# A change to a kernel

A Trainium2 kernel in raw Bass. Each change is traced through the code before it is run; then its result is given, and at the end why.

## The inputs

From the reference program:

~~~python
kernel_name = 'mk_adaln_d1_jaxref_r8_41a9a2'
_drawn_inputs = setup_inputs
def setup_inputs(seed: int=0):
    np.random.seed(seed)
    _w = jnp.asarray
    def _L0_attn_setup():
        import jax, jax.numpy as jnp
        import numpy as np
        NUM_HEADS = 16
        key = jax.random.key(seed)
        k1, k2, k3 = jax.random.split(key, 3)
        B, S, H = (2, 256, 256)
        x = jax.random.normal(k1, (B, S, H), dtype=jnp.float32)
        lim_qkv = (6.0 / (H + 3 * H)) ** 0.5
        lim_out = (6.0 / (H + H)) ** 0.5
        Wqkv = jax.random.uniform(k2, (3 * H, H), jnp.float32, -lim_qkv, lim_qkv)
        bqkv = jnp.zeros((3 * H,), jnp.float32)
        Wout = jax.random.uniform(k3, (H, H), jnp.float32, -lim_out, lim_out)
        bout = jnp.zeros((H,), jnp.float32)
        return {'x': x, 'Wqkv': Wqkv, 'bqkv': bqkv, 'Wout': Wout, 'bout': bout}
    _L0_attn_in = _L0_attn_setup()
    def _L0_ffn_setup():
        import jax, jax.numpy as jnp
        import numpy as np
        E, H, I = (8, 256, 512)
        TOP_K = 1
        B, S = (1, 256)
        key = jax.random.key(seed)
        ks = jax.random.split(key, 7)
        std = 0.02
        return {'hidden_states': jax.random.normal(ks[0], (B, S, H), dtype=jnp.float32), 'router_w': jax.random.normal(ks[1], (E, H), dtype=jnp.float32) * std, 'gate_up_proj': jax.random.normal(ks[2], (E, H, 2 * I), dtype=jnp.float32) * std, 'down_proj': jax.random.normal(ks[3], (E, I, H), dtype=jnp.float32) * std, 'shared_gate_w': jax.random.normal(ks[4], (H, I), dtype=jnp.float32) * std, 'shared_up_w': jax.random.normal(ks[5], (H, I), dtype=jnp.float32) * std, 'shared_down_w': jax.random.normal(ks[6], (I, H), dtype=jnp.float32) * std}
    _L0_ffn_in = _L0_ffn_setup()
    _L0_c = _w((lambda *s: np.random.randn(*s).astype(np.float32) * 0.05)(4, 256))
    _L0_wmod = _w((lambda *s: np.random.randn(*s).astype(np.float32) * 0.05)(256, 6 * 256) * 256 ** (-0.5))
    _d = {'L0_attn_x': _L0_attn_in['x'], 'L0_attn_Wqkv': _L0_attn_in['Wqkv'], 'L0_attn_bqkv': _L0_attn_in['bqkv'], 'L0_attn_Wout': _L0_attn_in['Wout'], 'L0_attn_bout': _L0_attn_in['bout'], 'L0_ffn_router_w': _L0_ffn_in['router_w'], 'L0_ffn_gate_up_proj': _L0_ffn_in['gate_up_proj'], 'L0_ffn_down_proj': _L0_ffn_in['down_proj'], 'L0_ffn_shared_gate_w': _L0_ffn_in['shared_gate_w'], 'L0_ffn_shared_up_w': _L0_ffn_in['shared_up_w'], 'L0_ffn_shared_down_w': _L0_ffn_in['shared_down_w'], 'L0_c': _L0_c, 'L0_wmod': _L0_wmod}
    _x0 = _d['L0_attn_x']
    _d['L0_attn_x'] = jax.random.normal(jax.random.fold_in(jax.random.key(seed), 1), (4, 512, 256), dtype=_x0.dtype)
    del _x0
    return _d
def setup_inputs(seed=0):
    import zlib
    import numpy as np
    out = dict(_drawn_inputs(seed))
    spreads = {'L0_attn_bqkv': (0.0, 0.309), 'L0_attn_bout': (0.0, 0.332)}
    factors = {'L0_ffn_router_w': 8.0,
     'L0_ffn_gate_up_proj': 8.0,
     'L0_ffn_down_proj': 8.0,
     'L0_ffn_shared_gate_w': 8.0,
     'L0_ffn_shared_up_w': 8.0,
     'L0_ffn_shared_down_w': 8.0}
    for name, (base, spread) in spreads.items():
        noise = np.random.default_rng([zlib.crc32(name.encode()), seed]).standard_normal(out[name].shape)
        drawn = base * np.exp(spread * noise) if base else spread * noise
        out[name] = jnp.asarray(drawn.astype(out[name].dtype))
    for name, factor in factors.items():
        out[name] = (out[name] * factor).astype(out[name].dtype)
    return out
~~~

## The kernel

This version passes the check below. Parts that the changes do not touch are left out, as marked.

~~~python
import numpy as np
import concourse.bass as bass
from concourse import mybir
from contextlib import ExitStack
F32, F16, BF16, I32 = mybir.dt.float32, mybir.dt.float16, mybir.dt.bfloat16, mybir.dt.int32
U32 = mybir.dt.uint32
ALU = mybir.AluOpType
ACT = mybir.ActivationFunctionType
AX = mybir.AxisListType
P = 128
B, S, H = 4, 512, 256
NH, HD = 16, 16
E, I = 8, 512
TT = S // P
NT = B * TT
KC = H // P
FC = I // P
RT = NT + E - 1
# ... lines 19 to 22 left out
ROW = 520
OOB = 1 << 20
NEG = -1e30
# ... lines 26 to 38 left out
def key_units():
    return [(0, i, 1) for i in range(4)] + [(1, i, 1) for i in range(4)] + [(2, 0, 2), (2, 2, 2), (3, 0, 4)]
# ... lines 41 to 50 stand in the diff
    ctx = ExitStack()
    with ctx:
        def sb(name, shape, dt=F32):
            return ctx.enter_context(nc.sbuf_tensor(name, shape, dt))
        def sem(name):
            return ctx.enter_context(nc.semaphore(name))
        qk_d = nc.dram_tensor("qk_d", [2, 4, H, S], F16).ap()
# ... lines 58 to 60 left out
        xs_d = nc.dram_tensor("xs_d", [RT * P, ROW // 2], U32).ap()
        W = sb("W", [P, (E + 1) * WX], F16)
        x_sb = sb("x_sb", [P, NT, H])
        row = sb("row", [P, NT, ROW], F16)
# ... lines 65 to 69 left out
        ident = sb("ident", [P, P])
        ident16 = sb("ident16", [P, P], F16)
        identb = sb("identb", [P, P], BF16)
        maskb = sb("maskb", [P, P], BF16)
# ... lines 74 to 83 left out
        sac = sb("sac", [P, KC, B])
# ... lines 85 to 110 left out
        base = sb("base", [P, E])
        posf = sb("posf", [P, NT, E])
        posr = sb("posr", [P, NT])
        pos_i = sb("pos_i", [P, NT], I32)
# ... lines 115 to 119 left out
        fill = fillb[:, :]
# ... lines 121 to 126 left out
        wq16 = early(2 * KC * 3 * H, F16).rearrange("p (s k n) -> p s k n", s=2, k=KC)
        xn = early(TT * H).rearrange("p (t n) -> p t n", t=TT)
        h1 = early(2 * KC * S, F16).rearrange("p (s k n) -> p s k n", s=2, k=KC)
# ... lines 130 to 132 left out
        qk16 = early(4 * 2 * S, F16).rearrange("p (a c n) -> p a c n", a=4, c=2)
        qs, ks, v1 = [], [], []
        for _ in range(2):
# ... lines 136 to 142 left out
        bc = early(2 * 3 * H).rearrange("p (r n) -> p r n", r=2)
        o1 = early(TT * H).rearrange("p (t n) -> p t n", t=TT)
        h2f = o1
# ... lines 146 to 161 left out
        yo = ffn[:, 9 * I:10 * I].rearrange("p (r n) -> p r n", r=2)
# ... lines 163 to 165 left out
        bank = [ctx.enter_context(nc.psum_tensor(f"bank{i}", [P, 512], F32)) for i in range(8)]
        S0, S1, T0, T1, T2, OTb, M0, M1 = bank
        SB, TB, MB = [S0, S1], [T0, T1, T2], [M0, M1]
        s_const = sem("s_const")
# ... lines 170 to 179 left out
        s_zero = sem("s_zero")
# ... lines 181 to 184 left out
        s_gbb = sem("s_gbb")
# ... lines 186 to 192 left out
        s_h32 = sem("s_h32")
        s_h1l = sem("s_h1l")
        s_qkv = sem("s_qkv")
        s_qh = sem("s_qh")
        s_q32 = sem("s_q32")
# ... lines 198 to 204 stand in the diff
        s_mt = sem("s_mt")
        s_neg = sem("s_neg")
        s_ngw = sem("s_ngw")
        s_ng = [[sem(f"s_ng{r}_{f}") for f in range(2)] for r in range(2)]
# ... lines 209 to 219 left out
        s_x2 = sem("s_x2")
        s_mv2 = sem("s_mv2")
        s_rstd2 = sem("s_rstd2")
        s_hm = sem("s_hm")
        s_h2 = sem("s_h2")
        s_rh = sem("s_rh")
        s_rl = sem("s_rl")
# ... lines 227 to 243 left out
        s_ye = sem("s_ye")
        s_x3 = sem("s_x3")
        s_out = sem("s_out")
        s_fill = sem("s_fill")
        s_oh = sem("s_oh")
        s_rank = sem("s_rank")
        s_pos = sem("s_pos")
# ... lines 251 to 253 left out
        s_srow = sem("s_srow")
        s_sct = sem("s_sct")
# ... lines 256 to 267 left out
        s_rye = sem("s_rye")
        s_add = sem("s_add")
# ... lines 270 to 275 stand in the diff
                    "attn": (s_atl, KC * c + k + 1), "turn": (s_h32, KC * c + k + 1),
                    "out": (s_x2, TT * c + 2 * (k + 1)), "qk": (s_q32, 4 * c + k + 1),
                    "h2": ((s_hta, s_htd)[k % 2], c + 1), "route": (s_lg, c + 1)}[job]
# ... lines 279 to 289 left out
        def _(sp):
            sp.dma_start(x_sb[:, 0:TT, :], x[0].rearrange("(t p) n -> p t n", p=P)).then_inc(s_x[0], 16)
# ... lines 292 to 299 left out
            sp.dma_start(wo_s, woutT.rearrange("(k p) n -> p k n", p=P)).then_inc(s_wo, 16)
            sp.dma_start(rw_s[:, :, :], rwT.rearrange("(k p) n -> p k n", p=P)).then_inc(s_wo, 16)
# ... lines 302 to 318 stand in the diff
                for par in range(2):
                    for a, parts in enumerate(((0, 0, 1), (2, 3, 2))):
                        for j, part in enumerate(parts):
                            src = qk_d[r, part].rearrange("(h two d) n -> two d h n", two=2, d=HD)[par]
                            q0 = 64 * par + HD * j
                            dst = ks[r] if a else qs[r][:, :, par]
                            sp.dma_start(dst[q0:q0 + HD, hp], src[:, hp]).then_inc(s_stk[r][f], 16)
            def mod_rows(b):
                r = b % 2
                if b >= 2:
                    sp.wait_ge(s_rl, TT * (b - 1))
                sp.dma_start(bc[:, r, :], mod_d[b, 0:3 * H].partition_broadcast(P)).then_inc(s_bc[r], 16)
# ... lines 331 to 339 left out
            def expert_load(n):
# ... lines 341 to 345 left out
                dst = stage[:, n % 3, :]
                s = s_eld[n % 3]
                if e == E:
                    if u < 2:
                        sp.dma_start(dst[:, 0:I], sgw[u * P:(u + 1) * P, :]).then_inc(s, 16)
                        sp.dma_start(dst[:, I:2 * I], suw[u * P:(u + 1) * P, :]).then_inc(s, 16)
                    else:
                        sp.dma_start(dst.rearrange("p (f n) -> p f n", f=FC),
                                     sdw.rearrange("(f p) n -> p f n", p=P)).then_inc(s, 32)
                elif u < 2:
# ... lines 356 to 370 stand in the diff
            for b in range(-1, B):
                if b >= 0:
                    maxima_out(b, 1)
                    maxima(b, 1)
# ... lines 375 to 388 stand in the diff
            sp.dma_start(gbb[:, :, :], mod_d[:, 3 * H:4 * H].partition_broadcast(P)).then_inc(s_gbb, 16)
            for b in range(B):
                while loaded < min(NU, 12 + 5 * (b + 1) + 3):
                    expert_load(loaded)
                    loaded += 1
                sp.wait_ge(s_x3, TT * (b + 1))
                sp.dma_start(out[b].rearrange("(t p) n -> p t n", p=P),
                             x_sb[:, TT * b:TT * (b + 1), :]).then_inc(s_out, 16)
            for r in range(RT):
                if r == 0:
                    sp.wait_ge(s_sct, 16 * NT)
# ... lines 400 to 404 left out
                sp.dma_start(row[:, r % NT, :].bitcast(U32), xs_d[P * r:P * (r + 1), :]).then_inc(s_ld[r % NT], 16)
        @block.gpsimd
        def _(po):
            g = nc.gpsimd
            n_po = [0]
            def link(ins):
                n_po[0] += 1
                ins.then_inc(s_po, 1)
                po.wait_ge(s_po, n_po[0])
            link(g.memset(ident[:, :], 0.0))
            link(g.affine_select(out=ident[:, :], in_=ident[:, :], compare_op=ALU.not_equal, fill=1.0,
                                 base=0, pattern=[[-1, P]], channel_multiplier=1))
            g.tensor_copy(ident16[:, :], ident[:, :])
            g.memset(neghalf[:, :], -0.5).then_inc(s_const, 1)
            po.wait_ge(s_const, 1)
# ... lines 420 to 439 stand in the diff
                g.memset(onesE[:, :], 1.0)
                link(g.memset(tri16[:, :], 1.0))
                g.affine_select(out=tri16[:, :], in_=tri16[:, :], compare_op=ALU.is_ge, fill=0.0,
                                base=-1, pattern=[[1, P]], channel_multiplier=-1)
                g.iota(iw_i[:, :], pattern=[[-1, E]], base=E, channel_multiplier=0)
                g.iota(ij_i[:, :], pattern=[[P, NT]], base=0, channel_multiplier=0)
                link(g.iota(it_i[:, :], pattern=[[1, RT]], base=0, channel_multiplier=0))
                g.tensor_copy(iw[:, :], iw_i[:, :])
                g.tensor_copy(ij[:, :], ij_i[:, :])
                g.tensor_copy(it[:, :], it_i[:, :])
                g.iota(row32[:, :, 257].bitcast(I32), pattern=[[P, NT]], base=0, channel_multiplier=1)
                g.iota(row32[:, :, 258].bitcast(I32), pattern=[[1, B], [0, TT]], base=0, channel_multiplier=0)
                link(g.memset(row32[:, :, 259], 0.0))
            def rstd(ve, mv, rs, b, ready, done):
                c = slice(TT * b, TT * (b + 1))
                po.wait_ge(ready, b + 1)
                link(g.tensor_scalar(ve[:, c], mv[:, c, 1], EPS, 0.0, ALU.add, ALU.add))
                g.tensor_tensor(rs[:, c], ve[:, c], neghalf[:, :], ALU.pow).then_inc(done, 1)
            def h_low(b, k):
                po.wait_ge(s_h32, KC * b + k + 1)
                if b and k == 0:
                    po.wait_ge(s_qkv, 6 * b)
# ... lines 462 to 469 stand in the diff
                po.wait_ge(s_bc[b % 2], 16 * (b // 2 + 1))
                po.wait_ge(s_xn, TT * (b + 1))
                if b == 0:
                    po.wait_ge(s_bias, 48)
                link(g.tensor_tensor(bga, boutb, bc[:, b % 2, 0:H], ALU.mult))
                for t in range(TT):
                    i = g.tensor_tensor(x_sb[:, TT * b + t], x_sb[:, TT * b + t], bga, ALU.add)
                link(i)
                g.tensor_copy(ve1[0:1, 0:1], ve1[0:1, 0:1]).then_inc(s_xb, 1)
            def mask(G, j):
                po.wait_ge(s_exp, UNITS * G + CUM[j])
# ... lines 481 to 501 stand in the diff
                        mask(NG * b + n // UNITS, CUM.index(n % UNITS + 1))
                    for job, c, k in side_jobs(b, n):
                        if job == "stats1":
                            rstd(ve1, mv1, rs1, c, s_mv, s_rstd)
                        elif job == "turn":
                            h_low(c, k)
                        elif job == "qk":
                            qk_low(c, k)
# ... lines 510 to 534 stand in the diff
                    po.wait_ge(s_u, FC * B)
                if r >= GR:
                    po.wait_ge(s_rye, r - GR + 1)
                g.indirect_dma_start(gbr[r % GR], None, gb_d,
                                     bass.IndirectOffsetOnAxis(ap=row32[:, r % NT, 258:259].bitcast(U32), axis=0)
# ... lines 540 to 542 left out
            po.wait_ge(s_out, 16 * B)
            for r in range(RT):
                po.wait_ge(s_rye, r + 1)
                g.indirect_dma_start(out.rearrange("b s n -> (b s) n"),
                                     bass.IndirectOffsetOnAxis(ap=row32[:, r % NT, 257:258].bitcast(U32), axis=0),
                                     ry[r % YR], None, bounds_check=B * S - 1, oob_is_err=False,
                                     compute_op=ALU.add).then_inc(s_add, 16)
# ... lines 550 to 553 left out
        def _(ac):
            a = nc.scalar
            ac.wait_ge(s_c, 16)
            a.activation(cs[:, 1], cs[:, 0], ACT.Silu).then_inc(s_sc, 1)
            ac.wait_ge(s_wq, 16)
            a.activation(wq16[:, 0], wq_s, ACT.Copy, scale=WS).then_inc(s_wh, 1)
            def other_high():
                ac.wait_ge(s_wo, 32)
                a.activation(wo16[:, 0], wo_s, ACT.Copy, scale=WS).then_inc(s_wh, 1)
                a.activation(rw16[:, 0], rw_s[:, :, :], ACT.Copy, scale=WS).then_inc(s_wh, 1)
            def h_parts(b, k):
                ac.wait_ge(s_xt, KC * b + k + 1)
                if b == 0 and k == 0:
                    ac.wait_ge(s_col, 1)
                if b and k == 0:
# ... lines 569 to 587 stand in the diff
                G, n = N // UNITS, N % UNITS
                j, i, m = KU[n]
                w = S - P * j
                ac.wait_ge(s_st, N + 1)
                if i == 0 and G:
                    ac.wait_ge(s_pv, 4 * (G - 1) + j + 1)
# ... lines 594 to 596 left out
            def outs(G):
                ac.wait_ge(s_pv, 4 * G + 4)
                if G >= 2:
                    ac.wait_ge(s_rt, G - 1)
                a.activation(OTs[:, G % 2], OTb[:, :], ACT.Copy).then_inc(s_ote, 1)
            def attn_high(b, k):
                ac.wait_ge(s_at, KC * b + k + 1)
# ... lines 604 to 609 stand in the diff
                             side_bank("h2", b, 0)[:, :].bitcast(F16).rearrange("p (k n) -> p k n", k=KC),
                             ACT.Copy).then_inc(s_hta, 1)
            def split_high(n):
                e, u = unit_list[n]
# ... lines 614 to 620 stand in the diff
                    ac.wait_ge(s_pv, 16 * B)
                elif n == 18:
                    ac.wait_ge(s_o, NT)
                elif n == 24:
                    ac.wait_ge(s_rl, NT)
                c = place(e) + STEP * u
                a.activation(W[:, c:c + STEP], stage[:, n % 3, :],
                             ACT.Copy, scale=WS).then_inc(s_eh, 1)
# ... lines 629 to 633 left out
            for b in range(-1, B):
                for n in range(BU):
# ... lines 636 to 640 left out
                    for job, c, k in side_jobs(b, n):
                        if job == "turn":
                            h_parts(c, k)
                        elif job == "qk":
# ... lines 645 to 650 stand in the diff
                        for u in early_splits(b, n // UNITS):
                            split_high(u)
            outs(NG * B - 1)
            def hidden_high(n):
                ac.wait_ge(s_hid, n + 1)
                if n >= FC and n % FC == 0:
                    ac.wait_ge(s_y, TT * (n // FC))
                a.activation(hT[:, 0, n % FC], hid[:, n % 2], ACT.Copy).then_inc(s_hh, 1)
            split = 12
            for n in range(NT):
                ac.wait_ge(s_g, n + 1)
                if n >= 2:
                    ac.wait_ge(s_hid, n - 1)
                a.activation(g32[:, n % 2], [S0, M0][n % 2][:, :], ACT.Silu,
                             scale=1.0 / WS).then_inc(s_silu, 1)
                if n:
                    hidden_high(n - 1)
# ... lines 668 to 679 stand in the diff
            def routed_high(r):
                ac.wait_ge(s_rht, r + 1)
                if r >= 2:
                    ac.wait_ge(s_ry, r - 1)
                a.activation(rhT[:, r % 2, 0].rearrange("p f n -> p (f n)"), T1[:, :],
                             ACT.Copy).then_inc(s_rhh, 1)
            for r in range(RT + 1):
                if r:
                    routed_high(r - 1)
                if r < RT:
                    ac.wait_ge(s_rg, r + 1)
                    if r >= 2:
                        ac.wait_ge(s_rhid, r - 1)
# ... lines 693 to 695 left out
        def _(ve):
            v = nc.vector
            n_dv = [0]
            def link(ins):
                n_dv[0] += 1
                ins.then_inc(s_dv, 1)
                ve.wait_ge(s_dv, n_dv[0])
# ... lines 703 to 710 left out
            def norm1(b):
# ... lines 712 to 715 left out
                for t in range(TT):
                    n = TT * b + t
                    v.tensor_scalar(xn[:, t], x_sb[:, n], mv1[:, n, 0:1], rs1[:, n:n + 1],
# ... lines 719 to 726 stand in the diff
                    dst = v1[b % 2][:, NH * 17 * t:NH * 17 * (t + 1)].rearrange("p (h d) -> p h d", d=17)
                    src = M1[:, H * (t % 2):H * (t % 2 + 1)].rearrange("p (h d) -> p h d", d=HD)
                    v.scalar_tensor_tensor(dst[:, :, 0:HD], src, 1.0 / WS,
                                           bvb.rearrange("p (h d) -> p h d", d=HD),
                                           ALU.mult, ALU.add).then_inc(s_v, 1)
# ... lines 732 to 779 left out
            def normalise(G):
# ... lines 781 to 788 left out
                dst = an.rearrange("p t (h two d) -> p two t h d", two=2, d=HD)[:, par, :, hp0:hp0 + 4]
# ... lines 790 to 797 left out
            def residual(b, k):
                for t in (2 * k, 2 * k + 1):
# ... lines 800 to 802 left out
                    if t == 0:
                        ve.wait_ge(s_xb, b + 1)
                        if b:
                            ve.wait_ge(s_rl, TT * b)
                    link(v.scalar_tensor_tensor(o1[:, t], side_bank("out", b, k)[:, H * (t % 2):H * (t % 2 + 1)],
                                                1.0 / WS, bc[:, b % 2, 0:H], ALU.mult, ALU.mult))
                    v.tensor_tensor(x_sb[:, n], x_sb[:, n], o1[:, t], ALU.add).then_inc(s_x2, 1)
            def stats2(b):
                ve.wait_ge(s_x2, TT * (b + 1))
# ... lines 812 to 817 left out
            def scale2(b, t):
                n = TT * b + t
                ve.wait_ge(s_mv2, b + 1)
# ... lines 821 to 826 stand in the diff
                              side_bank("h2", b, 1)[:, :].bitcast(F16).rearrange("p (k n) -> p k n", k=KC)
# ... lines 828 to 833 left out
            def split_low(n):
                e, u = unit_list[n]
                ve.wait_ge(s_eh, n + 1)
                c = place(e) + STEP * u
# ... lines 838 to 847 stand in the diff
                for n in range(BU):
# ... lines 849 to 853 left out
                    for job, c, k in side_jobs(b, n):
# ... lines 855 to 862 left out
                        elif job == "attn":
                            attn_low(c, k)
                        elif job == "out":
                            residual(c, k)
                        elif job == "stats2":
# ... lines 868 to 873 stand in the diff
                            logits(c)
# ... lines 875 to 886 left out
            def hidden_low(n):
# ... lines 888 to 891 left out
                v.tensor_tensor(hT[:, 1, n % FC], hid[:, n % 2], hT[:, 0, n % FC], ALU.subtract).then_inc(s_hl, 1)
            def shared_out(b):
# ... lines 894 to 908 stand in the diff
                                     ALU.is_equal))
# ... lines 910 to 938 left out
            for n in range(NT):
# ... lines 940 to 948 left out
                if n == 1:
                    residual(B - 1, 0)
                    residual(B - 1, 1)
# ... lines 952 to 965 stand in the diff
            def rows_in(r):
# ... lines 967 to 970 left out
            def routed_low(r):
                ve.wait_ge(s_rhh, r + 1)
                v.tensor_tensor(rhT[:, r % 2, 1].rearrange("p f n -> p (f n)"), T1[:, :],
                                rhT[:, r % 2, 0].rearrange("p f n -> p (f n)"), ALU.subtract).then_inc(s_rhl, 1)
# ... lines 975 to 998 left out
        def _(pe):
            t_ = nc.tensor
            def split_mm(outp, pairs, **kw):
                prods = [p for (ah, al, bh, bl) in pairs for p in ((ah, bh), (ah, bl), (al, bh))]
                for n, (l, r) in enumerate(prods):
                    i = t_.matmul(outp, l, r, start=(n == 0), stop=(n == len(prods) - 1), **kw)
                return i
# ... lines 1006 to 1020 left out
            last_job = []
            def take_bank(job, c, k):
                if last_job:
                    pe.wait_ge(*released(*last_job[-1]))
                last_job.append((job, c, k))
# ... lines 1026 to 1038 stand in the diff
                    sl = slice(P * t, P * (t + 1))
                    i = split_mm(M1[:, H * (t % 2):H * (t % 2 + 1)],
                                 [(h1[:, 0, k, sl], h1[:, 1, k, sl], wq16[:, 0, k, 2 * H:3 * H],
                                   wq16[:, 1, k, 2 * H:3 * H]) for k in range(KC)])
                i.then_inc(s_qkv, 1)
            def scores(N):
                b, gr = N // BU, N % BU // UNITS
                t, i0, m = QU[N % UNITS]
                r = b % 2
                par, hp0 = group_heads(gr)
# ... lines 1049 to 1056 stand in the diff
                bk = SB[N % 2]
                for i in range(m):
                    hp = hp0 + i0 + i
                    t_.matmul(bk[:, w * i:w * (i + 1)], qs[r][0:P - 2, hp, par, P * t:w],
                              ks[r][0:P - 2, hp, 0:w], start=(i == 0), stop=False, skip_group_check=True)
# ... lines 1062 to 1064 left out
            def max_turn(b, f):
                pe.wait_ge(s_mx, BU * b + BU // 2 * (f + 1))
                t_.transpose(M1[0:32, 0:P], mx[:, b % 2, f], ident[:, :]).then_inc(s_mt, 1)
# ... lines 1068 to 1124 left out
            def h2_turn(b, part):
                pe.wait_ge(s_rl, TT * (b + 1))
                o = side_bank("h2", b, part)[:, :].bitcast(F16)
                for k in range(KC):
                    for t in range(TT):
                        q = t_.transpose(o[:, S * k + P * t:S * k + P * (t + 1)],
                                         row[:, TT * b + t, H * part + P * k:H * part + P * (k + 1)],
                                         ident16[:, :])
                q.then_inc(s_ht, 1)
            def router(b):
                pe.wait_ge(s_hta, b + 1)
                pe.wait_ge(s_htd, b + 1)
                for t in range(TT):
                    sl = slice(S * b + P * t, S * b + P * (t + 1))
                    q = split_mm(side_bank("route", b, 0)[:, E * t:E * (t + 1)],
                                 [(h2T[:, 0, k, sl], h2T[:, 1, k, sl], rw16[:, 0, k], rw16[:, 1, k])
                                  for k in range(KC)])
                q.then_inc(s_r, 1)
# ... lines 1143 to 1153 stand in the diff
                    G = NG * b + n // UNITS
                    if b >= 0:
# ... lines 1156 to 1193 left out
            def shared_up(n):
# ... lines 1195 to 1200 left out
                if n == 1:
                    pe.wait_ge(s_nrm, NG * B)
                    pe.wait_ge(*released(*last_job[-1]))
# ... lines 1204 to 1209 left out
            def shared_down(b):
                pe.wait_ge(s_hl, FC * (b + 1))
                for t, bk in enumerate((T0, T1, T2, OTb)):
                    if b:
                        pe.wait_ge(s_ye, TT * (b - 1) + t + 1)
                    elif t == 0:
                        pe.wait_ge(s_lg, B)
                        pe.wait_ge(s_htd, B)
                        pe.wait_ge(s_hta, B)
                    sl = slice(P * t, P * (t + 1))
                    split_mm(bk[:, 0:H], [(hT[:, 0, f, sl], hT[:, 1, f, sl], we(E, 0, f, 0, H, True),
                                           we(E, 1, f, 0, H, True)) for f in range(FC)]).then_inc(s_y, 1)
            def ranks():
                pe.wait_ge(s_oh, 1)
                pe.wait_ge(s_ye, TT)
# ... lines 1225 to 1235 left out
            for n in range(NT):
# ... lines 1237 to 1239 left out
                    attn_turn(B - 1, 0)
                    attn_turn(B - 1, 1)
# ... lines 1242 to 1257 stand in the diff
                pe.wait_ge(s_ld[r % NT], 16 * (r // NT + 1))
                if r:
                    pe.wait_ge(s_rxe, r)
                else:
                    pe.wait_ge(s_ye, NT)
# ... lines 1263 to 1312 left out
def kernel(L0_attn_x, L0_attn_Wqkv, L0_attn_bqkv, L0_attn_Wout, L0_attn_bout, L0_ffn_router_w,
# ... lines 1314 to 1325 left out
    for name in _INS:
        a = np.ascontiguousarray(given[name])
        arrays["in_" + name] = a
        args.append(nc.dram_tensor("in_" + name, a.shape, mybir.dt.from_np(a.dtype), kind="ExternalInput").ap())
    args.append(nc.dram_tensor("out_0", (B, S, H), F32, kind="ExternalOutput").ap())
# ... lines 1331 to 1333 left out
~~~

## The check

Each version is built for the chip and then run in the instruction-level simulator with its race detector on. The run must end, and the outputs must be finite and agree with the reference within bounds. A version can fail by a data race, a semaphore race, a deadlock, NaN or inf, wrong values, a read of memory that it has not written, or a refusal by the build. The simulator fills memory that was never written with NaN and refuses most reads of bytes that still belong to an earlier tile. The race detector takes semaphore waits and drains, with what follows from them, as order. Queue order serves between TensorE's matmuls and transposes, except in the row-tile case below; on another engine it does not order a compute instruction's write after an earlier compute instruction's read, whatever the distance. It also counts as data races, when nothing orders them, two engines on one PSUM bank and 32-partition quadrant, reads included; two matmuls from different row tiles of one tiling mode into one bank and quadrant; and two Pool instructions in which different Q7 cores both read or both write the same 16 partitions, the cores being counted from each operand's start partition. A wait on an engine's compute instruction covers its earlier compute instructions. Most reads of SBUF or PSUM bytes last written under another tensor's name are refused, padding included.

## Change 1, to the kernel above

~~~diff
--- before.py
+++ after.py
@@ -41,10 +41,11 @@
 SIDE = [(1, "max", 0, 1), (4, "v", 1, 0), (5, "stats1", 2, 0), (6, "v", 1, 1),
         (9, "attn", -1, 0), (10, "norm1", 2, 0), (11, "attn", -1, 1),
         (14, "turn", 2, 0), (16, "turn", 2, 1), (19, "out", -1, 0), (21, "out", -1, 1),
-        (22, "stats2", -1, 0), (24, "qk", 2, 0), (25, "scale2", -1, 0), (26, "qk", 2, 1),
-        (27, "scale2", -1, 1), (28, "qk", 2, 2), (29, "scale2", -1, 2), (30, "qk", 2, 3),
-        (31, "scale2", -1, 3), (32, "max", 1, 0), (35, "bias", 0, 0), (38, "h2", -1, 0),
-        (40, "h2", -1, 1), (42, "route", -1, 0)]
+        (22, "stats2", -1, 0), (23, "qk", 2, 0), (25, "scale2", -1, 0), (25, "qk", 2, 1), (26, "max", 1, 0),
+        (27, "scale2", -1, 1), (28, "parts2", -1, 0), (29, "scale2", -1, 2), (29, "qk", 2, 2),
+        (30, "parts2", -1, 1), (31, "scale2", -1, 3), (31, "qk", 2, 3), (33, "parts2", -1, 2),
+        (35, "parts2", -1, 3), (36, "bias", 0, 0), (38, "h2", -1, 0), (40, "h2", -1, 1),
+        (42, "route", -1, 0)]
 def side_jobs(b, n):
     return [(job, b + d, part) for at, job, d, part in SIDE if at == n and 0 <= b + d < B]
 def build(nc, x, wqkvT, bqkv, bqkc, woutT, bout, rwT, gup, down, sgw, suw, sdw, cT, wmod, out):
@@ -198,7 +199,7 @@
         s_ql = sem("s_ql")
         s_v = sem("s_v")
         s_xb = sem("s_xb")
-        s_qkw = [sem(f"s_qkw{r}") for r in range(2)]
+        s_qkw = [[sem(f"s_qkw{r}_{f}") for f in range(2)] for r in range(2)]
         s_stk = [[sem(f"s_stk{r}_{f}") for f in range(2)] for r in range(2)]
         s_s1 = sem("s_s1")
         s_mx = sem("s_mx")
@@ -270,6 +271,9 @@
         QU, KU = query_units(), key_units()
         def side_bank(job, c, k):
             tail = {"attn": [T0, T1], "out": [T2, OTb], "h2": [T0, T1], "route": [T2]}
+            head = {"turn": [M1, M0], "qk": [M1, M0, S0, S1]}
+            if c == 0 and job in head:
+                return head[job][k]
             return tail[job][k] if c == B - 1 and job in tail else M1
         def released(job, c, k):
             return {"max": (s_neg, 2 * c + k + 1), "v": (s_v, TT * c + 2 * (k + 1)),
@@ -302,17 +306,16 @@
             for b in range(1, B):
                 sp.dma_start(x_sb[:, TT * b:TT * (b + 1), :],
                              x[b].rearrange("(t p) n -> p t n", p=P)).then_inc(s_x[b], 16)
-            def qk_out(b):
+            def qk_out(b, f):
                 r = b % 2
-                sp.wait_ge(s_ql, 4 * (b + 1))
-                sp.dma_start(qk_d[r].rearrange("a (c p) n -> p (a c) n", p=P),
-                             qk16.rearrange("p a c n -> p (a c) n")).then_inc(s_qkw[r], 16)
+                sp.wait_ge(s_ql, 4 * b + 2 * (f + 1))
+                sp.dma_start(qk_d[r, :, P * f:P * (f + 1)].rearrange("a p n -> p a n"),
+                             qk16[:, :, f]).then_inc(s_qkw[r][f], 16)
             def stacks(b, f):
                 r = b % 2
-                sp.wait_ge(s_qkw[r], 16 * (b // 2 + 1))
+                sp.wait_ge(s_qkw[r][f], 16 * (b // 2 + 1))
                 if b == 0 and f == 0:
                     sp.wait_ge(s_zero, 1)
-                    sp.wait_ge(s_const, 2)
                 if b >= 2:
                     sp.wait_ge(s_st, BU * (b - 2) + BU // 2 * (f + 1))
                 hp = slice(4 * f, 4 * f + 4)
@@ -356,15 +359,16 @@
                     sp.dma_start(dst, gu_v[e, u]).then_inc(s, 32)
                 else:
                     sp.dma_start(dst.rearrange("p (f n) -> p f n", f=FC), dn_v[e]).then_inc(s, 32)
-            qk_out(0)
+            qk_out(0, 0)
             stacks(0, 0)
+            qk_out(0, 1)
             stacks(0, 1)
             sp.wait_ge(s_m4, 1)
             sp.dma_start(mod_d[:, :], m4[:, :]).then_inc(s_md, 16)
             sp.dma_start(gb_d[:, :], m4[:, 3 * H:4 * H]).then_inc(s_md, 16)
             sp.wait_ge(s_md, 32)
             mod_rows(0)
-            sp.wait_ge(s_const, 4)
+            sp.wait_ge(s_const, 3)
             sp.dma_start(xs_d.rearrange("(n p) w -> p n w", p=P),
                          fill.bitcast(U32).unsqueeze(1).to_broadcast([P, RT, ROW // 2])).then_inc(s_fill, 16)
             loaded = 0
@@ -375,14 +379,15 @@
                 while loaded < {-1: 0, 0: 3, 1: 3, 2: 6, 3: 15}[b]:
                     expert_load(loaded)
                     loaded += 1
-                if b + 2 < B:
-                    qk_out(b + 2)
-                    stacks(b + 2, 0)
                 if b + 1 < B:
                     maxima_out(b + 1, 0)
                     maxima(b + 1, 0)
-                    if b >= 0:
-                        mod_rows(b + 1)
+                if b + 2 < B:
+                    qk_out(b + 2, 0)
+                    stacks(b + 2, 0)
+                    qk_out(b + 2, 1)
+                if 0 < b + 1 < B:
+                    mod_rows(b + 1)
                 if b + 2 < B:
                     stacks(b + 2, 1)
             sp.wait_ge(s_xb, B)
@@ -420,20 +425,9 @@
             def constants():
                 link(g.tensor_copy(identb[:, :], ident[:, :]))
                 link(g.memset(maskb[:, :], 0.0))
-                link(g.affine_select(out=maskb[:, :], in_=maskb[:, :], compare_op=ALU.is_ge, fill=NEG,
-                                     base=0, pattern=[[-1, P]], channel_multiplier=1))
-                for r in range(2):
-                    for p0 in (32, 96):
-                        i = g.memset(ks[r][p0:p0 + 32], 1.0)
-                        if (r, p0) != (1, 96):
-                            link(i)
-                i.then_inc(s_const, 1)
+                g.affine_select(out=maskb[:, :], in_=maskb[:, :], compare_op=ALU.is_ge, fill=NEG,
+                                base=0, pattern=[[-1, P]], channel_multiplier=1).then_inc(s_const, 1)
                 po.wait_ge(s_const, 2)
-            def constants_late():
-                link(g.memset(v1[0], 1.0))
-                link(g.memset(v1[1], 1.0))
-                g.memset(qs[1].rearrange("p h two n -> p (h two n)").bitcast(F32), 0.0).then_inc(s_const, 1)
-                po.wait_ge(s_const, 3)
                 link(g.memset(fill, 0.0))
                 g.memset(fill[:, 514:516].bitcast(I32), OOB).then_inc(s_const, 1)
                 g.memset(ones16[:, :], 1.0)
@@ -462,8 +456,8 @@
                 g.tensor_tensor(h1[:, 1, k], h32[:, k], h1[:, 0, k], ALU.subtract).then_inc(s_h1l, 1)
             def qk_low(b, u):
                 po.wait_ge(s_q32, 4 * b + u + 1)
-                if b and u == 0:
-                    po.wait_ge(s_qkw[(b - 1) % 2], 16 * ((b - 1) // 2 + 1))
+                if b and u % 2 == 0:
+                    po.wait_ge(s_qkw[(b - 1) % 2][u // 2], 16 * ((b - 1) // 2 + 1))
                 g.tensor_tensor(qk16[:, 2 * (u % 2) + 1, u // 2], q32[:, u % 2],
                                 qk16[:, 2 * (u % 2), u // 2], ALU.subtract).then_inc(s_ql, 1)
             def bias_x(b):
@@ -481,21 +475,16 @@
                 d = PT[j][:, :, 0:P]
                 g.affine_select(out=d, in_=d, compare_op=ALU.is_ge, fill=0.0, base=0,
                                 pattern=[[0, 4], [1, P]], channel_multiplier=-1).then_inc(s_msk, 1)
-            def norm2_rows(b, t):
-                n = TT * b + t
-                po.wait_ge(s_hm, n + 1)
+            def modulate2(b, t):
+                po.wait_ge(s_hm, TT * b + t + 1)
                 link(g.tensor_tensor(h2f[:, t], h2f[:, t], bc[:, b % 2, 2 * H:3 * H], ALU.mult))
-                link(g.tensor_tensor(h2f[:, t], h2f[:, t], bc[:, b % 2, H:2 * H], ALU.add))
-                g.tensor_copy(row[:, n, 0:H], h2f[:, t]).then_inc(s_h2, 1)
-                po.wait_ge(s_h2, n + 1)
-                g.tensor_tensor(row[:, n, H:2 * H], h2f[:, t], row[:, n, 0:H], ALU.subtract).then_inc(s_rl, 1)
+                g.tensor_tensor(h2f[:, t], h2f[:, t], bc[:, b % 2, H:2 * H], ALU.add).then_inc(s_h2, 1)
             rstd(ve1, mv1, rs1, 0, s_mv, s_rstd)
-            constants()
             h_low(0, 0)
             h_low(0, 1)
             for u in range(4):
                 qk_low(0, u)
-            constants_late()
+            constants()
             for b in range(-1, B):
                 for n in range(BU):
                     if b >= 0 and n % UNITS + 1 in CUM:
@@ -510,25 +499,18 @@
                         elif job == "stats2":
                             rstd(ve2, mv2, rs2, c, s_mv2, s_rstd2)
                         elif job == "scale2":
-                            norm2_rows(c, k)
+                            modulate2(c, k)
                         elif job == "bias":
                             bias_x(c)
             rstd(ve2, mv2, rs2, B - 1, s_mv2, s_rstd2)
             for t in range(TT):
-                norm2_rows(B - 1, t)
-            scattered = 0
+                modulate2(B - 1, t)
+            po.wait_ge(s_pos, 1)
+            po.wait_ge(s_srow, 1)
+            po.wait_ge(s_fill, 16)
             for n in range(NT):
-                po.wait_ge(s_ye, n + 1)
-                g.tensor_tensor(x_sb[:, n], x_sb[:, n], yo[:, n % 2], ALU.add).then_inc(s_x3, 1)
-                if n == 3:
-                    po.wait_ge(s_pos, 1)
-                    po.wait_ge(s_srow, 1)
-                    po.wait_ge(s_fill, 16)
-                while scattered < min(NT, 2 * n if n >= 3 else 0):
-                    g.indirect_dma_start(xs_d, bass.IndirectOffsetOnAxis(
-                        ap=pos_i[:, scattered:scattered + 1].bitcast(U32), axis=0),
-                        row[:, scattered, :].bitcast(U32), None).then_inc(s_sct, 16)
-                    scattered += 1
+                g.indirect_dma_start(xs_d, bass.IndirectOffsetOnAxis(ap=pos_i[:, n:n + 1].bitcast(U32), axis=0),
+                                     row[:, n, :].bitcast(U32), None).then_inc(s_sct, 16)
             def gate_rows(r):
                 po.wait_ge(s_ld[r % NT], 16 * (r // NT + 1))
                 if r == 0:
@@ -569,19 +551,19 @@
                     ac.wait_ge(s_qkv, 6 * b)
                     ac.wait_ge(s_ql, 4 * b)
                 for dst, s in ((h1[:, 0, k], s_h1h), (h32[:, k], s_h32)):
-                    a.activation(dst, M1[:, :], ACT.Identity, bias=sac[:, k, b:b + 1],
+                    a.activation(dst, side_bank("turn", b, k)[:, :], ACT.Identity, bias=sac[:, k, b:b + 1],
                                  scale=cac[:, k, b:b + 1]).then_inc(s, 1)
             def qk_parts(b, u):
                 ac.wait_ge(s_qkv, 6 * b + u + 1)
-                if b and u == 0:
-                    ac.wait_ge(s_qkw[(b - 1) % 2], 16 * ((b - 1) // 2 + 1))
+                if b and u % 2 == 0:
+                    ac.wait_ge(s_qkw[(b - 1) % 2][u // 2], 16 * ((b - 1) // 2 + 1))
                 if u >= 2:
                     ac.wait_ge(s_ql, 4 * b + u - 1)
                 else:
                     ac.wait_ge(s_h1l, KC * (b + 1))
                 isk = u % 2
                 for dst, s in ((qk16[:, 2 * isk, u // 2], s_qh), (q32[:, u % 2], s_q32)):
-                    a.activation(dst, M1[:, :], ACT.Identity,
+                    a.activation(dst, side_bank("qk", b, u)[:, :], ACT.Identity,
                                  bias=bqk[:, 2 * isk + u // 2:2 * isk + u // 2 + 1],
                                  scale=1.0 / WS if isk else 0.25 / WS).then_inc(s, 1)
             def exps(N):
@@ -604,6 +586,10 @@
                 if b and k == 0:
                     ac.wait_ge(s_o, TT * b)
                 a.activation(aT[:, 0, k], side_bank("attn", b, k)[:, :], ACT.Copy).then_inc(s_ath, 1)
+            def rows_high(b, t):
+                n = TT * b + t
+                ac.wait_ge(s_h2, n + 1)
+                a.activation(row[:, n, 0:H], h2f[:, t], ACT.Copy).then_inc(s_rh, 1)
             def h2_high(b):
                 ac.wait_ge(s_ht, 2 * b + 1)
                 a.activation(h2T[:, 0, :, S * b:S * (b + 1)],
@@ -614,7 +600,8 @@
                 ac.wait_ge(s_eld[n % 3], 32 * (n // 3 + 1))
                 if n == 0:
                     ac.wait_ge(s_v, NT)
-                    ac.wait_ge(s_qkw[1], 16 * 2)
+                    ac.wait_ge(s_qkw[1][0], 16 * 2)
+                    ac.wait_ge(s_qkw[1][1], 16 * 2)
                 elif n == 6:
                     ac.wait_ge(s_pv, 16 * (B - 1))
                 elif n == 12:
@@ -645,6 +632,8 @@
                             qk_parts(c, k)
                         elif job == "attn":
                             attn_high(c, k)
+                        elif job == "parts2":
+                            rows_high(c, k)
                         elif job == "h2" and k == 0:
                             h2_high(c)
                     if n % UNITS == 8:
@@ -668,12 +657,15 @@
                 if n == 0:
                     attn_high(B - 1, 0)
                     attn_high(B - 1, 1)
+                if n == 1:
+                    for t in range(TT):
+                        rows_high(B - 1, t)
                 if split < NU:
                     split_high(split)
                     split += 1
-                if n == 3:
+                if n == 5:
                     h2_high(B - 1)
-                if n == 5:
+                if n == 7:
                     ac.wait_ge(s_top, 1)
                     a.activation(srow[:, :], top[:, :], ACT.Sigmoid).then_inc(s_sg, 1)
             hidden_high(NT - 1)
@@ -719,8 +711,6 @@
                                     ALU.subtract, ALU.mult).then_inc(s_xn, 1)
             def v_out(b, k):
                 ve.wait_ge(s_qkv, 6 * b + 5 + k)
-                if k == 0 and b == 0:
-                    ve.wait_ge(s_const, 3)
                 if k == 0 and b >= 2:
                     ve.wait_ge(s_pv, 16 * (b - 1))
                 for t in (2 * k, 2 * k + 1):
@@ -821,6 +811,10 @@
                 ve.wait_ge(s_rstd2, b + 1)
                 v.tensor_scalar(h2f[:, t], x_sb[:, n], mv2[:, n, 0:1], rs2[:, n:n + 1],
                                 ALU.subtract, ALU.mult).then_inc(s_hm, 1)
+            def rows_low(b, t):
+                n = TT * b + t
+                ve.wait_ge(s_rh, n + 1)
+                v.tensor_tensor(row[:, n, H:2 * H], h2f[:, t], row[:, n, 0:H], ALU.subtract).then_inc(s_rl, 1)
             def h2_low(b):
                 ve.wait_ge(s_ht, 2 * b + 2)
                 v.tensor_copy(h2T[:, 1, :, S * b:S * (b + 1)],
@@ -838,10 +832,16 @@
                 v.scalar_tensor_tensor(W[:, c + WE:c + WE + STEP], stage[:, n % 3, :], WS,
                                        W[:, c:c + STEP], ALU.mult, ALU.subtract).then_inc(s_el, 1)
             stats1(0)
-            v.memset(qs[0].rearrange("p h two n -> p (h two n)").bitcast(F32), 0.0).then_inc(s_zero, 1)
             norm1(0)
             low_qkv()
             modulation_columns()
+            for r in range(2):
+                v.memset(qs[r].rearrange("p h two n -> p (h two n)").bitcast(F32), 0.0)
+                for p0 in (32, 96):
+                    i = v.memset(ks[r][p0:p0 + 32], 1.0)
+                i.then_inc(s_zero, 1)
+            link(v.memset(v1[0], 1.0))
+            link(v.memset(v1[1], 1.0))
             modulation_rows()
             low_others()
             for b in range(-1, B):
@@ -868,6 +868,8 @@
                             stats2(c)
                         elif job == "scale2":
                             scale2(c, k)
+                        elif job == "parts2":
+                            rows_low(c, k)
                         elif job == "h2" and k == 1:
                             h2_low(c)
                         elif job == "route":
@@ -894,15 +896,21 @@
                 for t in range(TT):
                     n = TT * b + t
                     ve.wait_ge(s_y, n + 1)
+                    if n == 0:
+                        ve.wait_ge(s_gbb, 16)
                     if n >= 2:
                         ve.wait_ge(s_x3, n - 1)
-                    if n == 0:
-                        ve.wait_ge(s_gbb, 16)
                     v.scalar_tensor_tensor(yo[:, n % 2], [T0, T1, T2, OTb][t][:, 0:H], 1.0 / WS,
                                            gbb[:, b], ALU.mult, ALU.mult).then_inc(s_ye, 1)
+                    if t:
+                        add_shared(n - 1)
+                add_shared(TT * b + TT - 1)
+            def add_shared(n):
+                ve.wait_ge(s_ye, n + 1)
+                v.tensor_tensor(x_sb[:, n], x_sb[:, n], yo[:, n % 2], ALU.add).then_inc(s_x3, 1)
             def route():
                 ve.wait_ge(s_lg, B)
-                ve.wait_ge(s_const, 4)
+                ve.wait_ge(s_const, 3)
                 v.tensor_reduce(top[:, :], lg[:, :, :], AX.X, ALU.max).then_inc(s_top, 1)
                 ve.wait_ge(s_top, 1)
                 link(v.tensor_tensor(oh[:, :, :], lg[:, :, :], top[:, :].unsqueeze(2).to_broadcast([P, NT, E]),
@@ -952,14 +960,17 @@
                     stats2(B - 1)
                     for t in range(TT):
                         scale2(B - 1, t)
+                if n == 2:
+                    for t in range(TT):
+                        rows_low(B - 1, t)
                 if split < NU:
                     split_low(split)
                     split += 1
-                if n == 3:
+                if n == 5:
                     h2_low(B - 1)
                     logits(B - 1)
                     route()
-                if n == 6:
+                if n == 7:
                     slots()
             hidden_low(NT - 1)
             shared_out(B - 1)
@@ -1026,13 +1037,13 @@
             def turn(b, k):
                 pe.wait_ge(s_xn, TT * (b + 1))
                 for t in range(TT):
-                    i = t_.transpose(M1[:, P * t:P * (t + 1)], xn[:, t, P * k:P * (k + 1)], ident[:, :])
+                    i = t_.transpose(side_bank("turn", b, k)[:, P * t:P * (t + 1)], xn[:, t, P * k:P * (k + 1)], ident[:, :])
                 i.then_inc(s_xt, 1)
             def project_qk(b, u):
                 pe.wait_ge(s_wl, 1)
                 pe.wait_ge(s_h1l, KC * (b + 1))
                 c = H * (u % 2) + P * (u // 2)
-                split_mm(M1[:, :], [(wq16[:, 0, k, c:c + P], wq16[:, 1, k, c:c + P], h1[:, 0, k], h1[:, 1, k])
+                split_mm(side_bank("qk", b, u)[:, :], [(wq16[:, 0, k, c:c + P], wq16[:, 1, k, c:c + P], h1[:, 0, k], h1[:, 1, k])
                                     for k in range(KC)]).then_inc(s_qkv, 1)
             def project_v(b, half):
                 for t in (2 * half, 2 * half + 1):
@@ -1049,8 +1060,8 @@
                 if N % (BU // 2) == 0:
                     pe.wait_ge(s_stk[r][gr // 2], 16 * 12 * (b // 2 + 1))
                 if N == 0:
-                    pe.wait_ge(s_const, 3)
-                    pe.wait_ge(s_zero, 1)
+                    pe.wait_ge(s_const, 2)
+                    pe.wait_ge(s_q32, 4)
                 if N >= 2:
                     pe.wait_ge(s_mx, N - 1)
                 w = P * (t + 1)
@@ -1143,11 +1154,11 @@
             pe.wait_ge(s_const, 1)
             modulation_columns()
             for k in range(KC):
-                take_bank("turn", 0, k)
                 turn(0, k)
+            pe.wait_ge(s_h32, KC)
             for u in range(4):
-                take_bank("qk", 0, u)
                 project_qk(0, u)
+            last_job.append(("qk", 0, 0))
             modulation_rows()
             for b in range(-1, B):
                 for n in range(BU):
@@ -1242,16 +1253,16 @@
                 if n == 1:
                     output(B - 1, 0)
                     output(B - 1, 1)
-                if n == 3:
-                    h2_turn(B - 1, 0)
-                    h2_turn(B - 1, 1)
-                    pe.wait_ge(s_x2, TT * B)
-                    router(B - 1)
                 if b and n % FC == 1:
                     if b - 1 == 1:
                         pe.wait_ge(s_pos, 1)
                     shared_down(b - 1)
-                if n == 6:
+                if n == 5:
+                    pe.wait_ge(s_ye, TT)
+                    h2_turn(B - 1, 0)
+                    h2_turn(B - 1, 1)
+                    router(B - 1)
+                if n == 7:
                     ranks()
             shared_down(B - 1)
             def rows_turn(r):
~~~

### Trace

1. The hunks in order.
 - SIDE: "qk" and "max" jobs move; a "parts2" job is added at 28, 30, 33 and 35.
 - s_qkw becomes one semaphore per r and half f.
 - side_bank: a head table sends batch 0 "turn" to M1, M0 and "qk" to M1, M0, S0, S1.
 - SP: qk_out is split by f, stacks waits on the matching half, s_const 4 becomes 3, and maxima_out moves ahead of qk_out.
 - Pool: the ks, qs[1] and v1 memsets leave; norm2_rows becomes modulate2; the shared add leaves; the scatters form one loop.
 - ACT: head banks, half waits on s_qkw, new rows_high (s_rh), tail h2_high at n == 5, Sigmoid at n == 7.
 - DVE: new rows_low (s_rl), memsets of qs, ks and v1, new add_shared (s_x3), tail h2_low, logits and route at n == 5, slots at n == 7.
 - PE: head banks, scores waits, and the tail h2_turn and router move from n == 3 to n == 5, after shared_down, with a wait on s_ye; ranks moves to n == 7.

2. Halved s_qkw. qk_out(b, f) waits `s_ql, 4 * b + 2 * (f + 1)`. For b = 0 that is 2, then 4. Units u = 0, 1 write `qk16[:, 2 * (u % 2), u // 2]`, which is chunk c = 0; u = 2, 3 write c = 1. The DMA reads `qk16[:, :, f]`, so the counts match the half. Reuse: u = 0 waits s_qkw[prev][0] and u = 2 waits s_qkw[prev][1], on ACT and on Pool alike. For b = 3 the previous r is 0 and the count is 32, after batches 0 and 2. Half f holds heads 8f to 8f+7, which suits `hp = slice(4 * f, 4 * f + 4)`. This closes.

3. Moved memsets. Does stacks(1, 0) need s_zero at 2? It waits only on s_qkw[1][0], reached after s_ql 6. That needs batch 1's h1, hence its xn from norm1(1) on DVE, which the code issues after both r loops. A wait on a compute instruction covers the engine's earlier ones, so the memsets are complete. For r = 0, s_zero 1 sits on the second ks memset and covers the qs memset in front of it. v1 memsets are linked ahead of v_out on the same engine. Closed.

4. Head banks. In batch 0, turn k = 0 goes to M1 and k = 1 to M0; `pe.wait_ge(s_h32, KC)` precedes project_qk, so both ACT reads of each bank are over (s_h32 is on the second). project_qk(0, 2) and (0, 3) fill S0 and S1, and scores waits `s_q32, 4` before N = 0. `last_job.append(("qk", 0, 0))` gives s_q32 1, which frees M1. The banks modulation_rows uses stand on left-out lines, so nothing is settled about them here.

5. Row split. modulate2 writes h2f and raises s_h2; rows_high waits s_h2 n+1 and writes the high half of row; rows_low waits s_rh n+1, subtracts that high half from h2f and raises s_rl. residual for the next batch waits `s_rl, TT * b` before reusing o1, which is h2f, and that implies ACT's read through s_rh. In the tail, DVE issues scale2 at n = 1 and rows_low at n = 2; ACT's rows_high at n = 1 needs only Pool's modulate2(3). No cycle there.

6. Shared add on DVE. At n = 2 the code waits s_x3 ≥ 1, given by add_shared(0), issued after tile 1's s_ye write. yo alternates over two slots, so tile 2 overwrites slot 0 after its reader. Tile 0 of batch b finds add_shared(4b-1) already issued. Sound.

7. The tail on PE. Is the new place of h2_turn compatible with shared_down? In the loop the order is now `if b and n % FC == 1:` ... `shared_down(b - 1)`, then `if n == 5:` with `pe.wait_ge(s_ye, TT)`, h2_turn(3) and router(3). The line setting b is left out, but shared_down(B - 1) follows the loop, so the loop must supply batches 0, 1, 2 at three of n = 1, 5, 9, 13. shared_down(0) also needs s_hl ≥ 4, that is hidden tiles 0 to 3. So it is issued at n = 5, before the n == 5 block.

8. shared_down is not in the diff. For b = 0, t = 0 it still runs
 `pe.wait_ge(s_lg, B)`, `pe.wait_ge(s_htd, B)`, `pe.wait_ge(s_hta, B)`, all with B = 4. Who supplies the fourth counts? By side_jobs, "route" and "h2" have d = -1, so for b from -1 to 3 they cover c = 0, 1, 2 only. That leaves three increments on each of s_hta and s_htd, and s_lg at 3 by the count that released gives for "route", `(s_lg, c + 1)`.

9. The fourth increments. h2_high(3) is on ACT at n == 5 and waits `s_ht, 2 * b + 1` = 7. h2_low(3) on DVE waits s_ht 8. s_ht rises twice per batch, by `q.then_inc(s_ht, 1)` in h2_turn, and the side jobs reach only 6. Counts 7 and 8 come from h2_turn(3), which PE issues after shared_down(0). A wait on PE's queue stops its later instructions, so they are never issued. Before the change the n == 3 block supplied them two trips ahead of shared_down(0).

10. Does any other line let PE past? h2_high(3) exists only in the ACT tail and h2_low(3) only in the DVE tail; both stand behind s_ht. The new `pe.wait_ge(s_ye, TT)` adds a second loop: s_ye needs s_y from shared_down(0), which is the stalled call. No schedule breaks this, since the program orders are fixed.

11. Other dependents. ACT holds at h2_high(3), DVE at h2_low(3), Pool at s_pos, and SP at s_x3. The reads in T0 and T1 that the new s_ye wait protects are never reached.

12. Forecast. The halves of s_qkw, the memsets, the row split and the shared add hold on the printed lines. The certain fault is the PE cycle: shared_down(0) waits for s_hta, s_htd and s_lg at 4, and those need h2_turn(3) and router(3), which sit behind it on the same queue. A race earlier in the run on left-out lines is only a possibility. The run is expected to stop for ever at n = 5 of the shared-expert loop.

Verdict before the run: it deadlocks (chance of passing: 3 in 100).

### Result

The version deadlocked.

~~~text
DeadlockException: Deadlock detected!
simulate(): machine quiescent with 8 timeline(s) still parked — deadlock:
  Core 0: DVE waits for PE, PE waits for DVE.
  Core 0: DVE is stuck at I-2775 (EventSemaphore, just before kernel.py:903): s_y (Sem189) is 0 and must be >= 1. PE I-5515 (Matmult, kernel.py:1015) would add 1, but comes 12 instructions after I-5503, where PE is stuck; 15 more instructions would add to it.
  Core 0: PE is stuck at I-5503 (EventSemaphore, just before kernel.py:1015): s_lg (Sem175) is 3 and must be >= 4. DVE I-2802 (TensorScalarPtr, kernel.py:825) would add 1, but comes 15 instructions after I-2775, where DVE is stuck.
  Core 0: SP is stuck at I-285 (DMACopy, kernel.py:400): s_x3 (Sem191) is 0 and must be >= 4. DVE I-2780 (TensorTensor, kernel.py:910) would add 1, but comes 3 instructions after I-2775, where DVE is stuck; 15 more instructions would add to it.
  Core 0: ACT is stuck at I-1676 (Activation, kernel.py:647): s_y (Sem189) is 0 and must be >= 4. PE I-5515 (Matmult, kernel.py:1015) would add 1, but comes 12 instructions after I-5503, where PE is stuck; 15 more instructions would add to it.
  Core 0: PL is stuck at I-713 (EventSemaphore, just before kernel.py:512): s_pos (Sem196) is 0 and must be >= 1. DVE I-2853 (TensorCopy, kernel.py:938) would add 1, but comes 43 instructions after I-2775, where DVE is stuck.
~~~

## Trying a fix

Steps 8 and 9 found it. PE stands at the first of the three waits in shared_down(0), s_lg 3 against 4; DVE waits for s_y 1 in shared_out(0), ahead of h2_low(3) and logits(3). The new order needs shared_down(0) to wait for the tail attention and output readers instead: s_rl 16 follows those DVE reads.

~~~diff
--- before.py
+++ after.py
@@ -1225,7 +1225,5 @@
                         pe.wait_ge(s_ye, TT * (b - 1) + t + 1)
                     elif t == 0:
-                        pe.wait_ge(s_lg, B)
-                        pe.wait_ge(s_htd, B)
-                        pe.wait_ge(s_hta, B)
+                        pe.wait_ge(s_rl, NT)
                     sl = slice(P * t, P * (t + 1))
                     split_mm(bk[:, 0:H], [(hT[:, 0, f, sl], hT[:, 1, f, sl], we(E, 0, f, 0, H, True),
~~~

rows_low(3) raises s_rl to 16 at n == 2, after residual(3) read T2 and OTb and, likely, after attn_low followed ACT's reads of T0 and T1. shared_down(0) can then issue; s_ye 4 frees the banks for h2_turn(3), and s_pos guards T2 before shared_down(1). The new order needs no later PE work. The risk is a race on left-out lines, in modulation_rows or the aliased buffers, that the deadlock hid. Chance of passing: 76 in 100.

The patched version passed the check.

The pass shows that `s_rl` 16 can replace the three waits, and that the checker finds no race that the deadlock had hidden; the patched version was not run on a chip. It cures the fault and gives up nothing of the change: `s_hl` 4, from `hidden_low(3)`, likely follows `rows_low(3)` on DVE already. That ACT's reads of T0 and T1 are covered rests on printed lines: `rows_low(3)` waits for `s_rh`, which `rows_high(3)` raises after `attn_high(B - 1, 0)` and `attn_high(B - 1, 1)` on ACT.

## Why change 1 failed

The steps trace PE's queue, which closes a cycle by itself since `h2_turn(B - 1)` and `router(B - 1)` stand behind `shared_down(0)`, but they leave out DVE's part in the reported cycle. The fourth `s_lg` comes from `logits(B - 1)`, which the change issues on DVE at n == 5, after `shared_out(0)`. That call first waits for `s_y`, which the matmuls of `shared_down(0)` raise, so each increment lies behind the other's wait.

In the kernel before the change, the n == 3 blocks on PE, ACT and DVE supplied the counts, and none of them stood behind `shared_down(0)` or a wait for its results.

With the new order the three waits are not needed at batch 0, since the last h2 and route jobs use T0, T1 and T2 only afterwards. `router(B - 1)` waits for both h2 reads, and `s_pos` 1, awaited before `shared_down(1)`, comes after `logits(B - 1)` on DVE.

The rule comes from the code: a wait blocks the later instructions of its queue. A chip would hang too; the Trainium skill's page on debugging hangs lists unsatisfiable semaphore waits as a usual cause (not run).

The trace in hindsight. Steps 7 to 9 decided it.

Step 10 is false in "adds a second loop": the four `s_ye` come from `shared_out(0)`, fed by `shared_down(0)`, which PE issues before that wait; the patched version keeps the wait and passes.

Step 11 is false in "ACT holds at h2_high(3), DVE at h2_low(3)": ACT waits for `s_y` 4, likely in `hidden_high(4)`, and DVE for `s_y` 1 in `shared_out(0)`. So the trace missed DVE's part in the reported cycle. Its SP and Pool places match.

Step 4 left the banks of modulation_rows to left-out lines; the patched version's pass settles that for the checker.

To carry over. When a tail block moves past a call on an in-order queue, list every semaphore that the call waits on and check that no needed increment comes behind the call on its own engine or, on the engines that feed it, behind a wait for what the call produces.
